# A change to a kernel

A Trainium2 kernel in Tile for eight cores. Each change is traced through the code before it is run; then its result is given, and at the end why.

## The inputs

From the reference program:

~~~python
kernel_name = 'mk_hybrid_d1_jaxref_r4_33d7ad'
~~~

The reference program's inputs, by name, type and shape, before any split over the cores:

~~~text
L0_attn_a_x: bfloat16 [8, 1024, 256]
L0_attn_a_wq: bfloat16 [256, 256]
L0_attn_a_bq: bfloat16 [256]
L0_attn_a_wk: bfloat16 [256, 256]
L0_attn_a_bk: bfloat16 [256]
L0_attn_a_wv: bfloat16 [256, 256]
L0_attn_a_bv: bfloat16 [256]
L0_attn_a_wo: bfloat16 [256, 256]
L0_attn_a_bo: bfloat16 [256]
L0_attn_a_w3d: bfloat16 [3, 256]
L0_attn_a_b3d: bfloat16 [3]
L0_attn_b_Wkqv: bfloat16 [16, 256, 48]
L0_attn_b_bkqv: bfloat16 [16, 48]
L0_ffn_W_r: bfloat16 [256, 256]
L0_ffn_W_k: bfloat16 [256, 256]
L0_ffn_W_v: bfloat16 [256, 256]
L0_ffn_mu_r: bfloat16 [256]
L0_ffn_mu_k: bfloat16 [256]
~~~

## The kernel

This version passes the check below.

~~~python
import concourse.bass as bass
import concourse.tile as tile
from concourse import mybir
F = mybir.ActivationFunctionType
A = mybir.AluOpType
AX = mybir.AxisListType
f32 = mybir.dt.float32
bf = mybir.dt.bfloat16
GROUPS = [list(range(8))]
EPS = 1e-5
LIMIT = 60.0
def input_shard_spec():
    return {"L0_attn_a_x": (("core_a", "core_b", "hbm"), None, None)}
class K:
    def __init__(self, tc, ins, outs):
        self.tc, self.nc, self.ins, self.outs = tc, tc.nc, ins, outs
    def dep(self, later, earlier, why="order"):
        self.tc.add_manual_dep(
            later.ins, earlier.ins.name,
            mybir.DependencyInfo(mybir.DependencyClass.NoSync, mybir.DependencyReason.DATA),
            reason=why)
    def cp(self, eng, out, in_):
        return self.nc.scalar.copy(out, in_) if eng == "a" else self.nc.vector.tensor_copy(out, in_)
    def load(self):
        nc, c, ins = self.nc, self.c, self.ins
        nc.scalar.preload_act_table_set("sqrt_and_others")
        x = ins["L0_attn_a_x"].rearrange("o (t p) d -> p (o t) d", p=128)
        self.x1 = c.tile([128, 8, 256], bf, name="x1")
        for b in range(4):
            nc.sync.dma_start(out=self.x1[:, 2 * b:2 * b + 2, :], in_=x[:, 2 * b:2 * b + 2, :])
        self.w3 = c.tile([3, 256], bf, name="w3")
        nc.gpsimd.dma_start(out=self.w3[:], in_=ins["L0_attn_a_w3d"][:, :])
        self.nat, self.cols = {}, {}
        def nat(n, key, eng):
            t = c.tile([128, 2, 256], bf, name="nat_" + n)
            eng.dma_start(out=t[:], in_=ins[key].rearrange("(c p) d -> p c d", p=128))
            self.nat[n] = t
        def col(n, key, eng):
            t = c.tile([128, 2], bf, name="col_" + n)
            eng.dma_start(out=t[:], in_=ins[key].rearrange("(c p) -> p c", p=128))
            self.cols[n] = t
        nat("wo", "L0_attn_a_wo", nc.scalar)
        nat("wv", "L0_attn_a_wv", nc.scalar)
        nat("wk", "L0_ffn_W_k", nc.scalar)
        nat("wr", "L0_ffn_W_r", nc.sync)
        nat("wz", "L0_ffn_W_v", nc.sync)
        col("muk", "L0_ffn_mu_k", nc.sync)
        col("mur", "L0_ffn_mu_r", nc.sync)
        col("bv", "L0_attn_a_bv", nc.sync)
        self.bo = c.tile([1, 256], bf, name="bo")
        nc.sync.dma_start(out=self.bo[:], in_=ins["L0_attn_a_bo"].rearrange("(o d) -> o d", o=1))
        self.wq_nat = c.tile([128, 2, 16, 48], bf, name="wq_nat")
        wsrc = ins["L0_attn_b_Wkqv"].rearrange("h (c p) f -> p c h f", p=128)
        for cc in range(2):
            nc.sync.dma_start(out=self.wq_nat[:, cc], in_=wsrc[:, cc])
        self.bk = c.tile([1, 16, 48], bf, name="bk")
        nc.sync.dma_start(out=self.bk[:], in_=ins["L0_attn_b_bkqv"].rearrange("(o h) f -> o h f", o=1))
    def consts(self):
        nc, c = self.nc, self.c
        self.ones = c.tile([128, 512], bf, name="ones")
        nc.vector.memset(self.ones[:], 1.0)
        idt = c.tile([128, 128], bf, name="idt")
        nc.vector.memset(idt[:], 1.0)
        nc.gpsimd.affine_select(idt[:], idt[:], pattern=[[1, 128]], compare_op=A.is_equal, fill=0.0,
                                base=0, channel_multiplier=-1)
        self.idt = idt
        self.mhalf = c.tile([128, 8], f32, name="mhalf")
        nc.vector.memset(self.mhalf[:], -0.5)
        self.negm = c.tile([128, 128], bf, name="negm")
        nc.vector.memset(self.negm[:], -1.0 / 256)
        self.RQ = c.tile([128, 8, 18], bf, name="RQ")
        self.RK = c.tile([128, 8, 18], bf, name="RK")
        nc.vector.memset(self.RQ[:], 1.0)
        nc.vector.memset(self.RK[:], 1.0)
        self.Vp = c.tile([128, 8, 257], bf, name="Vp")
        nc.vector.memset(self.Vp[:, :, 256:257], 1.0)
        self.rs1 = c.tile([128, 8], f32, name="rs1")
    def consts_late(self):
        nc, c = self.nc, self.c
        self.e0 = c.tile([128, 128], bf, name="e0")
        nc.gpsimd.memset(self.e0[:], 0.0)
        nc.gpsimd.memset(self.e0[0:1, :], 1.0)
        self.xnT = []
        for l in range(2):
            t = c.tile([128, 2, 1026], bf, name=f"xnT_f{l}")
            nc.gpsimd.memset(t[:, :, 0:2], 0.0)
            self.xnT.append(t)
        self.V = c.tile([128, 8, 16, 17], bf, name="V")
        nc.gpsimd.memset(self.V[:, :, :, 16:17], 1.0)
    def transposed(self, name):
        nc = self.nc
        src = self.nat[name]
        p = self.pm.tile([128, 2, 256], bf, tag="m", name="wT_ps")
        for dc in range(2):
            for cc in range(2):
                nc.tensor.transpose(p[:, cc, dc * 128:dc * 128 + 128], src[:, dc, cc * 128:cc * 128 + 128], self.idt[:])
        return p
    def weights_a(self):
        nc, c = self.nc, self.c
        p = self.pm.tile([128, 2, 4], bf, tag="m", name="w3_ps")
        for cc in range(2):
            nc.tensor.transpose(p[:, cc, 0:3], self.w3[:, cc * 128:cc * 128 + 128], self.idt[0:3, 0:3])
        w3T = c.tile([128, 2, 3], bf, name="w3T")
        nc.vector.tensor_copy(w3T[:], p[:, :, 0:3])
        p = self.pm.tile([128, 2, 3], f32, tag="m", name="w3c_ps")
        for cc in range(2):
            nc.tensor.matmul(p[:, cc, :], lhsT=self.idt[:], rhs=w3T[:, cc, :], start=True, stop=False)
            for c2 in range(2):
                nc.tensor.matmul(p[:, cc, :], lhsT=self.negm[:], rhs=w3T[:, c2, :], start=False, stop=c2 == 1)
        self.w3T = c.tile([128, 2, 3], bf, name="w3c")
        nc.vector.tensor_copy(self.w3T[:], p[:])
    def weights_vo1(self):
        nc, c = self.nc, self.c
        p = self.transposed("wo")
        self.woT = c.tile([128, 2, 256], bf, name="woT")
        nc.scalar.copy(self.woT[:], p[:])
    def weights_vo2(self):
        nc, c = self.nc, self.c
        woT = self.woT
        self.vo_ps = p = self.pm.tile([128, 2, 256], f32, tag="m", name="wvo_ps")
        for cc in range(2):
            for ec in range(2):
                nc.tensor.matmul(p[:, cc, :], lhsT=self.nat["wv"][:, ec, cc * 128:cc * 128 + 128], rhs=woT[:, ec, :],
                                 start=ec == 0, stop=ec == 1)
        self.wvo = c.tile([128, 2, 256], bf, name="wvo")
        nc.scalar.copy(self.wvo[:], p[:])
    def weights_vo3(self):
        nc, c = self.nc, self.c
        woT = self.woT
        for cc in range(2):
            p = self.pm.tile([128, 256], f32, tag="m", name="wvm_ps")
            nc.tensor.matmul(p[:], lhsT=self.idt[:], rhs=self.wvo[:, cc, :], start=True, stop=False)
            for c2 in range(2):
                nc.tensor.matmul(p[:], lhsT=self.negm[:], rhs=self.wvo[:, c2, :], start=False, stop=c2 == 1)
            if cc == 0:
                self.wvc = c.tile([128, 2, 256], bf, name="wvc")
            nc.scalar.copy(self.wvc[:, cc, :], p[:])
        pb = self.pm.tile([128, 256], f32, tag="m", name="ba_ps")
        bvb = c.tile([128, 2, 128], bf, name="bvb")
        nc.gpsimd.tensor_copy(bvb[:], self.cols["bv"][:, :, None].broadcast_to([128, 2, 128]))
        for ec in range(2):
            nc.tensor.matmul(pb[:], lhsT=bvb[:, ec, :], rhs=woT[:, ec, :], start=ec == 0, stop=False)
        nc.tensor.matmul(pb[:], lhsT=self.ones[0:1, 0:128], rhs=self.bo[:], start=False, stop=True)
        ba = c.tile([128, 256], f32, name="ba")
        nc.scalar.copy(ba[:], pb[:])
        self.ba = ba
    def x1bias(self, t):
        self.nc.gpsimd.tensor_tensor(self.x1b[:, t, :], self.x1[:, t, :], self.ba[:], A.add)
    def weights_ffn1(self, k):
        nc, c = self.nc, self.c
        n, mu = (("wk", "muk"), ("wr", "mur"))[k]
        m32 = c.tile([128, 2, 2], f32, name="mu_" + n)
        nc.gpsimd.tensor_copy(m32[:, 0, :], self.cols[mu][:])
        nc.gpsimd.tensor_scalar(m32[:, 1, :], self.cols[mu][:], -1.0, 1.0, A.mult, A.add)
        p = self.transposed(n)
        w = c.tile([128, 2, 2, 256], bf, name="fw_" + n)
        for s in range(2):
            for cc in range(2):
                nc.scalar.activation(w[:, s, cc, :], p[:, cc, :], F.Copy, scale=m32[:, s, cc:cc + 1])
        self.fw[n] = w
    def weights_ffn2(self):
        nc, c = self.nc, self.c
        p = self.transposed("wz")
        w = c.tile([128, 2, 256], bf, name="fw_wz")
        nc.scalar.activation(w[:], p[:], F.Copy, scale=0.5)
        self.fw["wz"] = w
    def weights_qkv(self):
        nc, c = self.nc, self.c
        self.wv_ = c.tile([128, 3, 2, 256], bf, name="wkqv")
        for f in range(3):
            for cc in range(2):
                nc.gpsimd.tensor_copy(self.wv_[:, f, cc].rearrange("p (h f) -> p h f", f=16),
                                      self.wq_nat[:, cc, :, 16 * f:16 * f + 16])
        self.bV = c.tile([128, 256], bf, name="bV")
        nc.gpsimd.memset(self.bV[:], 0.0)
        nc.gpsimd.tensor_copy(self.bV[0:1].rearrange("p (h f) -> p h f", f=16), self.bk[:, :, 32:48])
        bq = c.tile([1, 256], bf, name="bq")
        nc.gpsimd.tensor_copy(bq[:].rearrange("p (h f) -> p h f", f=16), self.bk[:, :, 16:32])
        pb = self.pm.tile([128, 2], f32, tag="m", name="bq_ps")
        for g in range(2):
            nc.tensor.matmul(pb[:, g:g + 1], lhsT=bq[:, 128 * g:128 * g + 128], rhs=self.e0[0:1, 0:1], start=True, stop=True)
        self.bQ = c.tile([128, 2], f32, name="bQ")
        nc.vector.tensor_scalar(self.bQ[:], pb[:], 0.25, None, A.mult)
    def head_masks(self):
        nc, c = self.nc, self.c
        ind = c.tile([128, 8], bf, name="ind")
        nc.gpsimd.memset(ind[:], 1.0)
        nc.gpsimd.affine_select(ind[:], ind[:], pattern=[[-16, 8]], compare_op=A.is_ge, fill=0.0, base=0,
                                channel_multiplier=1)
        nc.gpsimd.affine_select(ind[:], ind[:], pattern=[[16, 8]], compare_op=A.is_ge, fill=0.0, base=15,
                                channel_multiplier=-1)
        self.ind = ind
        self.ind4 = c.tile([128, 4], bf, name="ind4")
        nc.gpsimd.tensor_tensor(self.ind4[:], ind[:, 0:4], ind[:, 4:8], A.add)
    def head_masks2(self):
        nc, c = self.nc, self.c
        self.hm4 = c.tile([128, 4, 256], bf, name="hm4")
        nc.vector.tensor_copy(self.hm4[:], self.ind4[:, :, None].broadcast_to([128, 4, 256]))
    def head_masks3(self):
        nc, c = self.nc, self.c
        self.hm = c.tile([128, 8, 256], bf, name="hm")
        self.dep(nc.gpsimd.tensor_copy(self.hm[:], self.ind[:, :, None].broadcast_to([128, 8, 256])), self.lastpow)
    def clear_q(self, g, h):
        m = self.nc.gpsimd.memset(self.QT[:, g, h:h + 2, 256:512], 0.0)
        self.dep(m, self.gate)
    def stats(self, x, nt, rs=None):
        nc, w = self.nc, self.w
        st = w.tile([128, 2, 6], f32, tag="st", name="st")
        mv = w.tile([128, 2, 2], f32, tag="mv", name="mv")
        if rs is None:
            rs = w.tile([128, 2], f32, tag="rs", name="rs")
        ve = w.tile([128, 2], f32, tag="ve", name="ve")
        for t in range(nt):
            nc.vector.bn_stats(st[:, t, :], x[t])
        for t in range(nt):
            nc.vector.bn_aggr(mv[:, t, :], st[:, t, :])
        nc.vector.tensor_scalar(ve[:, 0:nt], mv[:, 0:nt, 1], EPS, None, A.add)
        self.lastpow = nc.gpsimd.tensor_tensor(rs[:, 0:nt], ve[:, 0:nt], self.mhalf[:, 0:nt], A.pow)
        return mv, rs
    def rawT(self, b):
        nc = self.nc
        p = self.pm.tile([128, 2, 256], bf, tag="m", name="xT_ps")
        for t in range(2):
            for cc in range(2):
                nc.tensor.transpose(p[:, cc, t * 128:t * 128 + 128], self.x1[:, 2 * b + t, cc * 128:cc * 128 + 128], self.idt[:])
        self.cp("a", self.aT[:, :, 256 * b:256 * b + 256], p[:])
    def pos(self):
        nc, w = self.nc, self.w
        nt = 8
        p = self.pm.tile([128, nt, 3], f32, tag="m", name="pos_ps")
        for t in range(nt):
            for cc in range(2):
                a = 128 * t
                nc.tensor.matmul(p[:, t, :], lhsT=self.aT[:, cc, a:a + 128], rhs=self.w3T[:, cc], start=cc == 0, stop=cc == 1)
        Q, R = self.RQ, self.RK
        Qv = Q[:, :, 0:12].rearrange("p t (a b j) -> p t a b j", a=2, b=2)
        Rv = R[:, :, 0:12].rearrange("p t (a b j) -> p t b a j", a=2, b=2)
        pr = w.tile([128, nt, 3], f32, tag="pr", name="pr")
        nc.vector.tensor_tensor(pr[:], p[:], self.rs1[:, :, None].broadcast_to([128, nt, 3]), A.mult)
        pb = pr[:, :, None, :].broadcast_to([128, nt, 2, 3])
        pt = w.tile([128, nt, 3], f32, tag="ptl", name="ptl")
        pq = w.tile([128, nt, 3], f32, tag="pq", name="pq")
        sv = w.tile([128, nt, 1], f32, tag="sv", name="sv")
        sr = w.tile([128, nt, 1], f32, tag="sr", name="sr")
        nc.vector.tensor_copy(Qv[:, :, 0], pb)
        nc.vector.tensor_tensor(Qv[:, :, 1], pb, Qv[:, :, 0], A.subtract)
        nc.vector.tensor_tensor(pt[:], Qv[:, :, 0, 0], Qv[:, :, 1, 0], A.add)
        nc.vector.tensor_scalar(Rv[:, :, 0], Qv[:, :, 0], -2.0, None, A.mult)
        nc.vector.tensor_tensor(pq[:], pt[:], pt[:], A.mult)
        nc.vector.tensor_scalar(Rv[:, :, 1], Qv[:, :, 1], -2.0, None, A.mult)
        nc.vector.reduce_sum(sv[:], pq[:], axis=AX.X)
        nc.vector.tensor_copy(Q[:, :, 12:13], sv[:])
        nc.vector.tensor_tensor(sr[:], sv[:], Q[:, :, 12:13], A.subtract)
        nc.vector.tensor_copy(Q[:, :, 13:14], sr[:])
        nc.vector.tensor_tensor(Q[:, :, 14:15], sr[:], Q[:, :, 13:14], A.subtract)
        nc.vector.tensor_copy(R[:, :, 15:18], Q[:, :, 12:15])
    def posT(self, b):
        nc = self.nc
        ps = self.pm.tile([18, 2, 256], bf, tag="m", name="posT_ps")
        for t in range(2):
            i = 2 * b + t
            nc.tensor.transpose(ps[:, 0, 128 * t:128 * t + 128], self.RQ[:, i], self.idt[:])
            nc.tensor.transpose(ps[:, 1, 128 * t:128 * t + 128], self.RK[:, i], self.idt[:])
        self.cp("d" if b % 2 == 0 else "a", self.RT[:, :, 256 * b:256 * b + 256], ps[:])
    def g_vproj(self, b, e):
        nc = self.nc
        p = self.pm.tile([128, 2, 256], f32, tag="m", name="vp_ps")
        for t in range(2):
            for cc in range(2):
                nc.tensor.matmul(p[:, t, :], lhsT=self.aT[:, cc, 256 * b + 128 * t:256 * b + 128 * t + 128],
                                 rhs=self.wvc[:, cc, :], start=cc == 0, stop=cc == 1)
        yield 1024, 0
        for t in range(2):
            i = 2 * b + t
            if e == "a":
                nc.scalar.activation(self.Vp[:, i, 0:256], p[:, t, :], F.Copy, scale=self.rs1[:, i:i + 1])
            else:
                nc.vector.tensor_scalar(self.Vp[:, i, 0:256], p[:, t, :], self.rs1[:, i:i + 1], None, A.mult)
        self.E(e, 662, 528)
    def dist(self, b):
        nc, w = self.nc, self.w
        n = 512 * b + 384
        d = self.c.tile([128, n], f32, name=f"dist{b}")
        out = []
        blocks = [(j, 256 * b, 256, 256 * j) for j in range(2 * b + 1)] + [(2 * b + 1, 256 * b + 128, 128, 256 * (2 * b + 1))]
        for lo in range(0, n, 1024):
            hi = min(n, lo + 1024)
            s = self.ps.tile([128, 1024], f32, tag="sc", name="sq_ps")
            for (j, q0, nq, off) in blocks:
                if lo <= off < hi:
                    nc.tensor.matmul(s[:, off - lo:off - lo + nq], lhsT=self.RT[:, 1, 128 * j:128 * j + 128],
                                     rhs=self.RT[:, 0, q0:q0 + nq], start=True, stop=True)
            nc.vector.tensor_scalar(d[:, lo:hi], s[:, 0:hi - lo], 0.0, None, A.max)
            out.append(nc.scalar.activation(d[:, lo:hi], d[:, lo:hi], F.Sqrt))
        self.d[b] = d
        return out
    def expa(self, b):
        nc = self.nc
        n = 512 * b + 384
        P = self.c.tile([128, n], bf, name=f"Pa{b}")
        out = [nc.scalar.activation(P[:], self.d[b][:], F.Exp, scale=-0.25)]
        for t in range(2):
            off = 256 * (2 * b) if t == 0 else 256 * (2 * b + 1)
            self.gate = nc.gpsimd.affine_select(P[:, off:off + 128], P[:, off:off + 128], pattern=[[1, 128]], compare_op=A.is_ge,
                                    fill=0.0, base=0, channel_multiplier=-1)
        self.Pa[b] = P
        return out
    def g_ava(self, i0, nt):
        nc, w = self.nc, self.w
        for i in range(i0, i0 + nt):
            b, t = i // 2, i % 2
            P = self.Pa[b]
            o = self.pm.tile([128, 257], f32, tag="m", name="oa_ps")
            for j in range(i + 1):
                off = 256 * j + 128 * t if j <= 2 * b else 256 * j
                nc.tensor.matmul(o[:], lhsT=P[:, off:off + 128], rhs=self.Vp[:, j, :], start=j == 0, stop=j == i)
                if j % 3 == 2 and j < i:
                    yield 768, 0
            yield 257 * (i % 3 + 1), 0
            rd = w.tile([128, 1], f32, tag="rd", name="rd")
            nc.vector.reciprocal(rd[:], o[:, 256:257])
            nc.vector.scalar_tensor_tensor(self.x2[:, i, :], o[:, 0:256], rd[:], self.x1b[:, i, :], A.mult, A.add)
            self.D(620)
    def D(self, ns, after=0.0):
        self.tD = max(self.tD, self.pe + 100, after) + ns + 50
        return self.tD
    def C(self, ns, after=0.0):
        self.tA = max(self.tA, self.pe + 120, after) + ns
        return self.tA
    def E(self, eng, d, a):
        return (self.C(a) if eng == "a" else self.D(d)) + 120
    def g_ln(self, x, nt, dst, e):
        ms = self.stats(x, nt)
        yield 0, self.D(480 * nt + 200) + 600 + 160 * nt
        nc, w = self.nc, self.w
        mv, rs = ms
        p = self.pm.tile([128, 2, 256], bf, tag="m", name="lnT_ps")
        xns = []
        for t in range(nt):
            xn = w.tile([128, 256], bf, tag="xn", name="xn")
            nc.vector.tensor_scalar(xn[:], x[t], mv[:, t, 0:1], rs[:, t:t + 1], A.subtract, A.mult)
            xns.append(xn)
        yield 0, self.D(256 * nt) + 100
        for t in range(nt):
            for cc in range(2):
                nc.tensor.transpose(p[:, cc, t * 128:t * 128 + 128], xns[t][:, cc * 128:cc * 128 + 128], self.idt[:])
        yield 256 * nt, 0
        self.cp(e, dst, p[:, :, 0:nt * 128])
        yield 0, self.E(e, 198 + 66 * nt, 478)
    def g_ffn(self, l, xin, xout, i0, nt, e):
        nc, w = self.nc, self.w
        T = self.xnT[l]
        n = nt * 128
        t0 = 2 + 128 * i0
        yield from self.g_ln([xin[:, i0 + t, :] for t in range(nt)], nt, T[:, :, t0:t0 + n], e)
        while self.shifted[l, "in"] < i0:
            yield 0, self.pe + 100
        self.shifted[l, "in"] = i0 + nt
        pk = self.pm.tile([128, 2, 256], f32, tag="m", name="k_ps")
        q = 0
        for m in range(2):
            for s in range(2):
                for cc in range(2):
                    nc.tensor.matmul(pk[:, m, 0:n], lhsT=self.fw["wk"][:, s, cc, 128 * m:128 * m + 128],
                                     rhs=T[:, cc, t0 - s:t0 - s + n], start=(s == 0 and cc == 0), stop=(s == 1 and cc == 1))
                    q += n
                    if q >= 768:
                        yield q, 0
                        q = 0
        kr = w.tile([128, 2, n], bf, tag="kr", name="kr")
        if e == "a":
            nc.scalar.activation(kr[:], pk[:, :, 0:n], F.Relu)
            r0 = self.C(51 + 0.833 * 2 * n)
        else:
            nc.vector.tensor_scalar(kr[:], pk[:, :, 0:n], 0.0, None, A.max)
        k2 = w.tile([128, 2, n], bf, tag="k2", name="k2")
        if e == "a" and nt == 1:
            nc.scalar.activation(k2[:], kr[:], F.Square)
            rk = self.C(264) + 200
        else:
            nc.vector.tensor_tensor(k2[:], kr[:], kr[:], A.mult)
            rk = self.D(335, r0 + 120 if e == "a" else self.D(598)) + 100
        pr = self.pm.tile([128, 2, 256], f32, tag="m", name="r_ps")
        for t in range(nt):
            for s in range(2):
                for cc in range(2):
                    a = t0 - s + 128 * t
                    nc.tensor.matmul(pr[:, t, :], lhsT=T[:, cc, a:a + 128], rhs=self.fw["wr"][:, s, cc, :],
                                     start=(s == 0 and cc == 0), stop=(s == 1 and cc == 1))
                    q += 256
                    if q >= 768:
                        yield q, 0
                        q = 0
        yield q, 0
        th = w.tile([128, nt, 256], bf, tag="th", name="th")
        act = nc.scalar.activation(th[:], pr[:, 0:nt, :], F.Tanh, scale=0.5)
        if l == 0:
            self.later.append(act)
        rt = self.C(478)
        yield 0, rk
        pv = self.pm.tile([128, 2, 256], f32, tag="m", name="v_ps")
        for t in range(nt):
            for m in range(2):
                nc.tensor.matmul(pv[:, t, :], lhsT=k2[:, m, 128 * t:128 * t + 128], rhs=self.fw["wz"][:, m, :],
                                 start=m == 0, stop=m == 1)
            yield 512, 0
        u = w.tile([128, nt, 256], bf, tag="u", name="u")
        nc.vector.scalar_tensor_tensor(u[:], th[:], 1.0, pv[:, 0:nt, :], A.add, A.mult)
        nc.vector.tensor_tensor(xout, u[:], xin[:, i0:i0 + nt, :], A.add)
        self.D(300 * nt + 168 * nt + 100, rt + 100)
    def g_qkv(self, i0, nt, e):
        nc = self.nc
        n = 128 * nt
        sl = slice(128 * i0, 128 * i0 + n)
        yield from self.g_ln([self.x3[:, i0 + t, :] for t in range(nt)], nt, self.bT[:, :, sl], e)
        wk, wq, wv = self.wv_[:, 0], self.wv_[:, 1], self.wv_[:, 2]
        pq = self.pm.tile([128, 2, 256], f32, tag="m", name="qq_ps")
        for g in range(2):
            for cc in range(2):
                nc.tensor.matmul(pq[:, g, 0:n], lhsT=wq[:, cc, 128 * g:128 * g + 128], rhs=self.bT[:, cc, sl],
                                 start=cc == 0, stop=cc == 1)
            yield 2 * n, 0
        q = self.qall[:, :, sl]
        for g in range(2):
            if e == "a" and g == 1:
                nc.scalar.activation(q[:, g, :], pq[:, g, 0:n], F.Identity, bias=self.bQ[:, g:g + 1], scale=0.25)
            else:
                nc.vector.tensor_scalar(q[:, g, :], pq[:, g, 0:n], 0.25, self.bQ[:, g:g + 1], A.mult, A.add)
        rq = self.D(2 * n + 130)
        s4 = slice(128 * (i0 - 4), 128 * (i0 - 4) + n)
        if i0 < 4:
            for g in range(2):
                nc.vector.tensor_tensor(self.QT4[:, g, :, sl], q[:, g][:, None, :].broadcast_to([128, 4, n]), self.hm4[:, :, 0:n], A.mult)
                rq = self.D(2.15 * n + 60)
        elif i0 < 6:
            for g in range(2):
                nc.vector.tensor_tensor(self.QT[:, g, :, s4], q[:, g][:, None, :].broadcast_to([128, 8, n]), self.hm[:, :, 0:n], A.mult)
                rq = self.D(4.3 * n + 60)
        else:
            for h in range(8):
                rows = slice(16 * h, 16 * h + 16)
                nc.sync.dma_start(out=self.QT[rows, :, h, s4], in_=q[rows, :, :])
            rq += 5500
        pk = self.pm.tile([128, 2, 256], f32, tag="m", name="kk_ps")
        for g in range(2):
            for cc in range(2):
                nc.tensor.matmul(pk[:, g, 0:n], lhsT=wk[:, cc, 128 * g:128 * g + 128], rhs=self.bT[:, cc, sl],
                                 start=cc == 0, stop=cc == 1)
            yield 2 * n, 0
        self.cp(e, self.KT[:, :, sl], pk[:, :, 0:n])
        rq = max(rq, self.E(e, 300 * nt, 51 + 214 * nt))
        p = self.pm.tile([128, 2, 256], f32, tag="m", name="vv_ps")
        for t in range(nt):
            a = 128 * (i0 + t)
            for cc in range(2):
                nc.tensor.matmul(p[:, t, :], lhsT=self.bT[:, cc, a:a + 128], rhs=wv[:, cc, :], start=cc == 0, stop=False)
            nc.tensor.matmul(p[:, t, :], lhsT=self.e0[:], rhs=self.bV[:], start=False, stop=True)
            yield 768, 0
        self.cp(e, self.V[:, i0:i0 + nt, :, 0:16], p[:, 0:nt].rearrange("p t (h f) -> p t h f", f=16))
        yield 0, max(rq, self.E(e, 300 * nt, 51 + 214 * nt)) + 100
    def g_layer1(self, i0, nt, e):
        b = i0 // 2
        if i0 % 2 == 0:
            yield from self.g_vproj(b, e)
            if b not in self.Pa:
                self.later.extend(self.expa(b))
            if b == 0:
                self.later.extend(self.expa(1) + self.expa(2))
                self.C(2107)
                self.weights_ffn1(1)
                self.weights_ffn2()
                self.run_pe(1024, 1024)
                self.C(1910)
            yield 0, self.C(430 * (b + 1)) + 850
            if b:
                self.x1bias(2 * b)
                self.x1bias(2 * b + 1)
        while any(k not in self.Pa for k in range(b + 1)):
            yield 0, self.pe + 100
        yield from self.g_ava(i0, nt)
        if i0 in (2, 4):
            for h in range(0, 8, 2):
                self.clear_q(i0 // 2 - 1, h)
        yield from self.g_ffn(0, self.x2, self.x3[:, i0:i0 + nt, :], i0, nt, e)
        if i0 == 2:
            self.head_masks3()
        yield from self.g_qkv(i0, nt, e)
        self.done.update(range(i0, i0 + nt))
    def steps(self):
        out = []
        for i in range(8):
            for g in range(2):
                for jj in range(i + 1):
                    out.append((i, i if jj == 0 else jj - 1, g))
        return out
    def score(self, st, rowtiled):
        i, j, g = st
        nc = self.nc
        qs, ks = slice(128 * i, 128 * i + 128), slice(128 * j, 128 * j + 128)
        s = self.ps.tile([128, 2, 512], f32, tag="sc", name="s_ps")
        if i >= 4:
            qs = slice(128 * (i - 4), 128 * (i - 4) + 128)
        if rowtiled or i < 4:
            for m in range(2):
                rows = slice(64 * m, 64 * m + 64)
                q = self.QT4[rows, g, :, qs] if i < 4 else self.QT[rows, g, 4 * m:4 * m + 4, qs]
                nc.tensor.matmul(s[:, m, :], lhsT=self.KT[rows, g, ks], rhs=q,
                                 start=True, stop=True, tile_position=(64 * m, 0))
            self.run_pe(0, 512, 535)
        else:
            for m in range(2):
                nc.tensor.matmul(s[:, m, :], lhsT=self.KT[:, g, ks], rhs=self.QT[:, g, 4 * m:4 * m + 4, qs],
                                 start=True, stop=True)
            self.run_pe(1024, 1024)
        return s
    def expb(self, st, s):
        i, j, g = st
        nc = self.nc
        p = self.pp.tile([128, 8, 128], bf, tag="p", name="p")
        nc.scalar.activation(p[:].rearrange("p h q -> p (h q)"), s[:].rearrange("p m n -> p (m n)"), F.Exp)
        if j == i:
            nc.gpsimd.affine_select(p[:], p[:], pattern=[[0, 8], [1, 128]], compare_op=A.is_ge, fill=0.0, base=0,
                                    channel_multiplier=-1)
        return p
    def avb(self, st, p):
        i, j, g = st
        nc, w = self.nc, self.w
        if self.avcnt.get(i, 0) == 0:
            self.av = self.pa.tile([128, 16, 17], f32, tag="av", name="av")
        n = self.avcnt.get(i, 0)
        self.avcnt[i] = n + 1
        total = 2 * (i + 1)
        av = self.av
        for q in range(8):
            h = 8 * g + q
            nc.tensor.matmul(av[:, h, :], lhsT=p[:, q, :], rhs=self.V[:, j, h, :],
                             start=n == 0 and q == 0, stop=n == total - 1 and q == 7, skip_group_check=True)
        if n == total - 1:
            rd = w.tile([128, 16], f32, tag="rdb", name="rdb")
            nc.vector.reciprocal(rd[:], av[:, :, 16])
            o = w.tile([128, 256], bf, tag="ob", name="ob")
            nc.vector.tensor_tensor(o[:].rearrange("p (h f) -> p h f", f=16), av[:, :, 0:16],
                                    rd[:, :, None].broadcast_to([128, 16, 16]), A.mult)
            nc.vector.tensor_tensor(self.x4[:, i, :], o[:], self.x3[:, i, :], A.add)
            self.D(1000)
            self.tiles_done.add(i)
    def g_out(self, cc, k, i0, nt):
        yield from self.g_ffn(1, self.x4, self.x5[k][:], i0, nt, "d")
        self.gather(cc, k, i0, nt)
    def run_pe(self, cols, count, ns=0.0):
        t0 = self.pe
        self.hist = [x for x in self.hist if x[0] > t0 - 3413]
        warm = sum(x[1] for x in self.hist) >= 3100
        self.pe += cols * (0.52 if warm else 0.84) + ns * (0.62 if warm else 1.0)
        self.hist.append((self.pe, count))
    def count(self):
        return sum(x[1] for x in self.hist if x[0] > self.pe - 3413)
    def dummy(self, out=None):
        if out is None:
            if self.fill is None:
                self.fill = self.ps.tile([128, 256], f32, tag="sc", name="fill")
            out = self.fill[:]
        self.nc.tensor.matmul(out, lhsT=self.idt[:], rhs=self.x1[:, 0, :], start=True, stop=True)
        self.run_pe(256, 256)
    def main(self, cc):
        self.done, self.tiles_done, self.avcnt, self.fill = set(), set(), {}, None
        steps = self.steps()
        self.pe = self.tA = self.tD = 0.0
        self.hist = []
        self.shifted = {(0, "in"): 0, (1, "in"): 0}
        work = [[self.g_layer1(i0, nt, "a" if i0 < 4 else "d"), 0.0, k]
                for k, (i0, nt) in enumerate(((0, 1), (1, 1), (2, 2), (4, 2), (6, 2)))]
        outs = list(enumerate(self.chunks))
        pend = []
        free = [0.0, 0.0]
        nexts = 0
        self.nb = 0
        while work or nexts < len(steps) or pend or outs:
            while outs and all(t in self.tiles_done for t in range(outs[0][1][0], sum(outs[0][1]))):
                k, (i0, nt) = outs.pop(0)
                work.append([self.g_out(cc, k, i0, nt), self.pe, 10 + k])
            cand = []
            if nexts < len(steps) and steps[nexts][0] in self.done:
                cand.append((free[0], 0, None))
            if pend:
                cand.append((min(x[0] for x in pend), 1, None))
            for it in work[:4]:
                cand.append((it[1], 2 + it[2], it))
            ready = [x for x in cand if x[0] <= self.pe]
            if not ready:
                t = min(x[0] for x in cand)
                if nexts == 0 and t - self.pe > 120 and self.count() < 3900:
                    self.dummy()
                else:
                    self.pe = t
                continue
            _, kind, it = min(ready, key=lambda x: x[1])
            if kind == 0:
                st = steps[nexts]
                nexts += 1
                if 7 in self.done:
                    if self.nb < 8:
                        self.bound_piece(self.nb)
                    elif self.nb == 8:
                        self.bound()
                    elif self.nb == 10:
                        self.bound_send(cc)
                    self.nb += 1
                if nexts == len(steps) - 4:
                    self.bound_read()
                sc = self.score(st, self.count() > 4000)
                self.tA = max(self.tA, self.pe + 150) + 904
                free = [free[1], self.tA + 120]
                p = self.expb(st, sc)
                pend.append([self.tA + (1300 if st[0] == st[1] else 120), st, p])
            elif kind == 1:
                x = min(pend, key=lambda x: x[0])
                pend.remove(x)
                self.avb(x[1], x[2])
                self.run_pe(0, 136, 230)
            else:
                try:
                    cols, after = next(it[0])
                    if cols:
                        self.run_pe(cols, cols)
                    it[1] = after
                except StopIteration:
                    work.remove(it)
        loads, (self.unsafe,) = self.nc.values_load_multi_w_load_instructions(self.fi[0:1, 0:1], min_val=0, max_val=128)
        for x in loads:
            if x.ins.engine == mybir.EngineType.SP:
                self.dep(x, self.stored)
    def bound_piece(self, k):
        nc = self.nc
        src, sl = (self.qall, self.KT)[k // 4], slice(256 * (k % 4), 256 * (k % 4) + 256)
        nc.vector.reduce_max(self.mx[:, k // 4, :, k % 4:k % 4 + 1], src[:, :, sl], axis=AX.X, apply_absolute_value=True)
    def bound(self):
        nc, w = self.nc, self.w
        m = w.tile([128, 2, 2, 1], f32, tag="mxa", name="mxa")
        nc.vector.reduce_max(m[:], self.mx[:], axis=AX.X)
        pr = w.tile([128, 2], bf, tag="mxp", name="mxp")
        nc.vector.tensor_tensor(pr[:], m[:, 0, :, 0], m[:, 1, :, 0], A.mult)
        self.mxp = pr
        self.bd = self.c.tile([128, 8, 16], bf, name="bd")
        self.dep(nc.gpsimd.tensor_copy(self.bd[:], self.hm[:, :, 0:16]), self.lastpow)
    def bound_send(self, cc):
        nc, w = self.nc, self.w
        p = self.pm.tile([128, 2], f32, tag="m", name="bnd_ps")
        nc.tensor.matmul(p[:], lhsT=self.bd[:].rearrange("p h f -> p (h f)"), rhs=self.mxp[:], start=True, stop=True)
        nc.vector.tensor_scalar(self.flag[:], p[:], LIMIT, None, A.is_gt)
        recv = cc.sems[len(self.chunks)]
        inc = cc.remote_dma_broadcast_einops(self.flags[:], self.flag[:], remote_sem=recv, repeat="R p f -> S p R f")
        cc.wait_inc(recv, inc, acquire=[self.flags[:]])
    def bound_read(self):
        nc, c = self.nc, self.c
        p = self.pm.tile([1, 16], f32, tag="m", name="flg_ps")
        nc.tensor.matmul(p[:], lhsT=self.ones[:, 0:1], rhs=self.flags[:].rearrange("p r f -> p (r f)"), start=True, stop=True)
        f = c.tile([1, 1], f32, name="flg")
        nc.vector.reduce_max(f[:], p[:], axis=AX.X)
        self.fi = c.tile([1, 1], mybir.dt.int32, name="fi")
        nc.vector.tensor_copy(self.fi[:], f[:])
    def safe_tile(self, i):
        nc, w = self.nc, self.w
        n = 128 * i + 128
        av = self.pa.tile([128, 16, 17], f32, tag="av", name="avs")
        for h in range(16):
            g, hh = h // 8, h % 8
            s = self.ps.tile([128, 1024], f32, tag="sc", name="ss_ps")
            for lo in range(0, n, 512):
                hi = min(n, lo + 512)
                if i < 4:
                    m = hh // 4
                    rows = slice(64 * m, 64 * m + 64)
                    nc.tensor.matmul(s[:, lo:hi], lhsT=self.QT4[rows, g, hh % 4, 128 * i:n], rhs=self.KT[rows, g, lo:hi],
                                     start=True, stop=True, tile_position=(64 * m, 0))
                else:
                    nc.tensor.matmul(s[:, lo:hi], lhsT=self.QT[:, g, hh, 128 * (i - 4):n - 512], rhs=self.KT[:, g, lo:hi],
                                     start=True, stop=True)
            sb = self.d[3]
            nc.vector.tensor_copy(sb[:, 0:n], s[:, 0:n])
            nc.gpsimd.affine_select(sb[:, 128 * i:n], sb[:, 128 * i:n], pattern=[[-1, 128]], compare_op=A.is_ge,
                                    fill=-3e38, base=0, channel_multiplier=1)
            m = w.tile([128, 1], f32, tag="sm", name="sm")
            nc.vector.reduce_max(m[:], sb[:, 0:n], axis=AX.X, negate=True)
            pb = self.Pa[3]
            nc.scalar.activation(pb[:, 0:n], sb[:, 0:n], F.Exp, bias=m[:])
            pt = self.pm.tile([128, 1024], bf, tag="m", name="spT_ps")
            for j in range(i + 1):
                nc.tensor.transpose(pt[:, 128 * j:128 * j + 128], pb[:, 128 * j:128 * j + 128], self.idt[:])
            pT = self.Pa[2]
            nc.scalar.copy(pT[:, 0:n], pt[:, 0:n])
            for j in range(i + 1):
                nc.tensor.matmul(av[:, h, :], lhsT=pT[:, 128 * j:128 * j + 128], rhs=self.V[:, j, h, :],
                                 start=h == 0 and j == 0, stop=h == 15 and j == i, skip_group_check=True)
        rd = w.tile([128, 16], f32, tag="rdb", name="rds")
        nc.vector.reciprocal(rd[:], av[:, :, 16])
        o = w.tile([128, 256], bf, tag="ob", name="os")
        nc.vector.tensor_tensor(o[:].rearrange("p (h f) -> p h f", f=16), av[:, :, 0:16],
                                rd[:, :, None].broadcast_to([128, 16, 16]), A.mult)
        nc.vector.tensor_tensor(self.x4[:, i, :], o[:], self.x3[:, i, :], A.add)
    def safe(self):
        nc, tc = self.nc, self.tc
        self.shifted[1, "in"] = 0
        for i in range(8):
            self.safe_tile(i)
        with tc.collective(replica_groups=GROUPS, shared_outs=[self.again[:]], sems=1) as cc:
            for b in range(4):
                for _ in self.g_ffn(1, self.x4, self.x5s[:, 2 * b:2 * b + 2, :], 2 * b, 2, "d"):
                    pass
            inc = cc.remote_dma_broadcast_einops(self.again[:], self.x5s[:].rearrange("p t d -> p (t d)"),
                                                 remote_sem=cc.sems[0], repeat="R p f -> S p R f")
            cc.wait_inc(cc.sems[0], inc, acquire=[self.again[:]])
            o = self.outs[0].rearrange("b (t p) d -> p b t d", p=128)
            for t in range(8):
                nc.sync.dma_start(out=o[:, :, t, :], in_=self.again[:, :, 256 * t:256 * t + 256])
    def gather(self, cc, idx, i0, nt):
        nc = self.nc
        recv = cc.sems[idx]
        ev = self.every[idx]
        x5 = self.x5[idx]
        inc = cc.remote_dma_broadcast_einops(ev[:], x5[:].rearrange("p t d -> p (t d)"), remote_sem=recv,
                                             repeat="R p f -> S p R f")
        cc.wait_inc(recv, inc, acquire=[ev[:]])
        o = self.outs[0].rearrange("b (t p) d -> p b t d", p=128)
        for t in range(nt):
            self.stored = nc.sync.dma_start(out=o[:, :, i0 + t, :], in_=ev[:, :, 256 * t:256 * t + 256])
    def run(self):
        tc, nc = self.tc, self.nc
        with tc.tile_pool(name="c", bufs=1) as self.c, tc.tile_pool(name="w", bufs=3) as self.w, \
                tc.tile_pool(name="pp", bufs=4) as self.pp, \
                tc.tile_pool(name="ps", bufs=2, space=bass.MemoryType.PSUM) as self.ps, \
                tc.tile_pool(name="pa", bufs=1, space=bass.MemoryType.PSUM) as self.pa, \
                tc.tile_pool(name="pm", bufs=3, space=bass.MemoryType.PSUM) as self.pm:
            c = self.c
            self.load()
            self.consts()
            self.aT = c.tile([128, 2, 1024], bf, name="aT")
            self.bT = c.tile([128, 2, 1024], bf, name="bT")
            self.RT = c.tile([18, 2, 1024], bf, name="RT")
            self.x1b = c.tile([128, 8, 256], bf, name="x1b")
            self.x2 = self.x1b
            self.x3 = c.tile([128, 8, 256], bf, name="x3")
            self.x4 = c.tile([128, 8, 256], bf, name="x4")
            self.KT = c.tile([128, 2, 1024], bf, name="KT")
            self.QT = c.tile([128, 2, 8, 512], bf, name="QT")
            self.QT4 = c.tile([128, 2, 4, 512], bf, name="QT4")
            self.d, self.Pa, self.fw = {}, {}, {}
            self.chunks = chunks = [(0, 2), (2, 2), (4, 2), (6, 1), (7, 1)]
            self.x5 = [c.tile([128, nt, 256], bf, name=f"x5_{k}") for k, (_, nt) in enumerate(chunks)]
            self.qall = c.tile([128, 2, 1024], bf, name="qall")
            self.mx = c.tile([128, 2, 2, 4], f32, name="mx")
            self.flag = c.tile([128, 2], bf, name="flag")
            self.flags = c.tile([128, 8, 2], bf, name="flags")
            self.x5s = self.x1
            self.again = nc.dram_tensor("again", [128, 8, 2048], bf)
            self.every = [c.tile([128, 8, nt * 256], bf, name=f"every{k}") for k, (_, nt) in enumerate(chunks)]
            sqs = []
            xs = [[self.x1[:, 2 * b + t, :] for t in range(2)] for b in range(4)]
            rs = [self.rs1[:, 2 * b:2 * b + 2] for b in range(4)]
            with tc.manual_schedule():
                fill = self.ps.tile([128, 512], f32, tag="sc", name="fill0")
                def dummies(n):
                    for _ in range(n):
                        nc.tensor.matmul(fill[:], lhsT=self.ones[:, 0:128], rhs=self.ones[:], start=True, stop=True)
                dummies(4)
                self.stats(xs[0], 2, rs[0])
                self.rawT(0)
                self.rawT(1)
                self.stats(xs[1], 2, rs[1])
                self.weights_a()
                self.rawT(2)
                self.rawT(3)
                for b in range(2, 4):
                    self.stats(xs[b], 2, rs[b])
                self.head_masks()
                self.pos()
                self.weights_vo1()
                dummies(2)
                self.weights_vo2()
                self.weights_ffn1(0)
                self.weights_vo3()
                dummies(2)
                for b in range(4):
                    self.posT(b)
                self.consts_late()
                self.x1bias(0)
                self.x1bias(1)
                for b in range(4):
                    sqs += self.dist(b)
                self.head_masks2()
                self.weights_qkv()
            self.later = []
            E = mybir.EngineType
            with tc.collective(replica_groups=GROUPS, shared_outs=[e[:] for e in self.every] + [self.flags[:]],
                               sems=len(chunks) + 1) as cc:
                with tc.manual_schedule(engines={E.PE, E.Activation}):
                    self.main(cc)
                for t in self.later:
                    for q in sqs:
                        self.dep(t, q)
            with tc.If(self.unsafe > 0):
                self.safe()
def kernel(tc, ins, outs):
    K(tc, ins, outs).run()
~~~

## The check

Each version is built for the chip and then run in the instruction-level simulator with its race detector on. The run must end, and the outputs must be finite and agree with the reference within bounds. A version can fail by a data race, a semaphore race, a deadlock, NaN or inf, wrong values, a read of memory that it has not written, or a refusal by the build. The simulator fills memory that was never written with NaN and refuses most reads of bytes that still belong to an earlier tile. Tile gives a tile its slot at its first write; tiles of one tag take their slots in the order in which the code first writes them, while other ready work may be reordered; a deadlock over slots is found when the kernel is built.

## Change 1, to the kernel above

~~~diff
--- before.py
+++ after.py
@@ -793,7 +793,7 @@
             E = mybir.EngineType
             with tc.collective(replica_groups=GROUPS, shared_outs=[e[:] for e in self.every] + [self.flags[:]],
                                sems=len(chunks) + 1) as cc:
-                with tc.manual_schedule(engines={E.PE, E.Activation}):
+                with tc.manual_schedule(engines={E.PE, E.Activation, E.DVE}):
                     self.main(cc)
                 for t in self.later:
                     for q in sqs:
~~~

### Trace

1. The diff has one hunk. `tc.manual_schedule(engines={E.PE, E.Activation})` around `self.main(cc)` becomes `{E.PE, E.Activation, E.DVE}`. No operand, shape, bank, tag or semaphore constant changes. What changes is that every `nc.vector` instruction emitted in `main` joins PE and ACT in code order. Touched indirectly are the `w` tags (`bufs=3`) that DVE writes or frees: `st`, `mv`, `rs`, `ve`, `xn`, `kr`, `k2`, `th`, `u`, `rd`, `rdb`, `ob`, `mxa`, `mxp`. So are the PSUM tags that DVE evacuates: `pm` (3 slots) and `pa` (1 slot).

2. Legality and space: the set gains a member of `E = mybir.EngineType`. The earlier block `with tc.manual_schedule():` names no engines and already contains DVE work. No new tile appears, so sizes stay put.

3. Data order: are any semaphores lost? None is hand-written on DVE. The Trainium skill (VectorE) warns that same-engine order does not make a read-after-write safe. Here, though, `bn_stats` to `bn_aggr`, or `reciprocal` to `scalar_tensor_tensor`, are tracked tile accesses, and the manual marking removes no dependency. No unordered pair arises from this line.

4. The danger is a cycle. With three engines in code order, each data edge runs from earlier code to later code, and so do the manual edges, among them:
   - `head_masks3` depends on `self.lastpow`, already emitted.
   - `clear_q` depends on `self.gate`, set in `expa`.
   - `later` depends on `sqs`, from the previous block.
   - The SP load depends on `self.stored`.

   None points forward. Only a slot wait can point forward, when a tile is first written in code while tiles whose last readers come later in code hold every slot of its tag.

5. Tags with no yield between first write and last read, and with no more tiles live at once in such a stretch than the tag has slots, cannot point forward. `st` and `ve` live and die inside `stats`. `rd` is written and read back to back in `g_ava`. `kr` is read by the next instruction, `u` by the next add, and `rdb` and `ob` inside the last `avb`. These close.

6. `mv` and `rs` live from `stats` over `yield 0, self.D(480 * nt + 200) + 600 + 160 * nt` to the `xn` write. A fourth `bn_aggr` ahead of the first reader would stop DVE in front of its own release. `work[:4]` permits four generators, so is four reached? First trips: generator 0 has one AV matmul (257 columns) and generator 1 has two. Generator 2 must first pass vproj, the wait with +850, and seven AV matmuls, about 1800 columns or 1 to 1.5 µs. Generator 3 has eleven. For nt=1 the modelled window is roughly 1.6 µs, so 0 and 1 tend to leave before 3 arrives. Output generators start one finished tile group at a time. Three looks reachable; four does not show, though the full timeline cannot be replayed by hand.

7. `xn` is tighter: nt=2 takes two slots, held until the transposes after `yield 0, self.D(256 * nt) + 100`. Generators 2 and 3, or 4 and an output, could ask for four slots of three. Then DVE stops at the second `xn` of B until A's first transposes. Is that a cycle? Only if PE, before those transposes, needs a DVE result emitted after B's `xn`. A's window is about 0.8 µs and A has the smaller kind, so it resumes soon. PE work in between is mainly scores and AVs fed by ACT, or B's own transposes. B's transposes do depend on the blocked `xn`, but they wait for B's later time, normally after A's. The block then drains.

8. PSUM: could a stalled DVE hold `pm` or `pa`? The `pa` reuse waits for `reciprocal` and the multiply emitted in the final `avb`, before the next `av` is first written. A `pm` tile is evacuated in code before its generator writes another. PE is already ordered in the passing kernel, where a fourth live `pm` tile in code order would stop PE too if each of the three tiles holding slots had remaining matmuls behind the blocked write. That bounds it independently of DVE order.

9. `k2` and `th` cross yields up to the `pv` matmuls and `u`. Four generators would have to be in that phase together. `th` is written by ACT in code order already; `k2` on DVE is the new exposure, and it again needs four at once. `bound_piece` reads `qall` and `KT` only after `7 in self.done`, so those writes are earlier in code.

10. Weighing: arithmetic and addresses are unchanged, and races gain no opening. The one credible failure is a build-time deadlock through a forward slot wait on `xn`, `mv` or `k2`. The riskiest access is the second `xn` write of an overlapping `g_ln`. It is closed by A's transposes following `yield 0, self.D(256 * nt) + 100`, with no DVE-fed PE work evident between. The forecast is a pass, with deadlock as the remainder.

Verdict before the run: it passes the check (chance of passing: 70 in 100).

### Result

The version deadlocked.

~~~text
concourse.bass_interp.DeadlockException: Deadlock detected!
Tile xn_1205 (needed by I-1206, InstTensorScalarPtr from kernel.py::341) is waiting for a slot of tag 'xn' (without tag= or offset=, a tile's tag is its name) of pool 'w' (bufs=3); all of that tag's slots are held by xn_1198, xn_1200, xn_1203.
Tile lnT_ps_1197 (needed by I-1272, InstMatmult from kernel.py::346) is waiting for a slot of tag 'm' of pool 'pm' (bufs=3); all of that tag's slots are held by kk_ps_1245, qq_ps_1228, vv_ps_1264.
If the tiles on a line above must be live at the same time, raise bufs= for their tag or give some of them another tag.
Core 0, ins I-1241, InstTensorScalarPtr from kernel.py::428 deadlocked waiting for instruction I-1206, InstTensorScalarPtr from kernel.py::341 to start in instruction I-1241
Core 0, ins I-1242, InstTensorScalarPtr from kernel.py::428 deadlocked waiting for instruction I-1241, InstTensorScalarPtr from kernel.py::428 to start in instruction I-1242
Core 0, ins I-1243, InstTensorTensor from kernel.py::437 deadlocked waiting for instruction I-1241, InstTensorScalarPtr from kernel.py::428 to complete in instruction I-1243
Core 0, ins I-1243, InstTensorTensor from kernel.py::437 deadlocked waiting for instruction I-1242, InstTensorScalarPtr from kernel.py::428 to start in instruction I-1243
Core 0, ins I-1244, InstTensorTensor from kernel.py::437 deadlocked waiting for instruction I-1243, InstTensorTensor from kernel.py::437 to start in instruction I-1244
Core 0, ins I-1259, InstReciprocal from kernel.py::540 deadlocked waiting for instruction I-1244, InstTensorTensor from kernel.py::437 to start in instruction I-1259
Core 0, ins I-1261, InstTensorTensor from kernel.py::542 deadlocked waiting for instruction I-1259, InstReciprocal from kernel.py::540 to complete in instruction I-1261
Core 0, ins I-1262, InstTensorTensor from kernel.py::544 deadlocked waiting for instruction I-1261, InstTensorTensor from kernel.py::542 to complete in instruction I-1262
[cut]
~~~

## Trying a fix

Step 7 names the right slot wait but wrongly lets it drain. Tag `xn` has three slots. Two `g_ln` calls with `nt=2` write `xn` one after the other: xn_1198, xn_1200 and xn_1203 hold the slots, and xn_1205 stops I-1206. Adding `E.DVE` puts I-1241 and I-1242, the `q` scaling that reads qq_ps_1228, behind I-1206. The transposes that free the first call's pair start, likely, at I-1272. That instruction needs a `pm` slot for lnT_ps_1197, but qq_ps_1228, kk_ps_1245 and vv_ps_1264 hold all three. The cycle closes through PSUM. The message is cut after I-1262. A repair can let overlapping `g_ln` calls hold both their tiles. A tag per `t` does this where the shortage arises, without enlarging the other `w` tags or the full PSUM.

~~~diff
--- before.py
+++ after.py
@@ -338,5 +338,5 @@
         xns = []
         for t in range(nt):
-            xn = w.tile([128, 256], bf, tag="xn", name="xn")
+            xn = w.tile([128, 256], bf, tag=f"xn{t}", name="xn")
             nc.vector.tensor_scalar(xn[:], x[t], mv[:, t, 0:1], rs[:, t:t + 1], A.subtract, A.mult)
             xns.append(xn)
~~~

Each `g_ln` takes at most one slot of `xn0` and one of `xn1`, so three calls can overlap, and I-1206 no longer waits for I-1272. The cost is three more 512-byte slots per partition, 1536 bytes, against an estimated 10 KiB free. Four calls in the window at once would still block, as would four live `mv`, `rs` or `k2`. A later PSUM wait behind DVE order may also have been hidden, which is the main remainder. Chance of passing: 77 in 100.

The patched version passed the check.

The run confirms that tags `xn0` and `xn1`, three slots each, cure the deadlock for the check with `E.DVE` kept; the patched version was not run on a chip. No order is added and no overlap lost; the price is 1536 bytes of SBUF per partition. The pass does not show that `mv`, `rs` and `k2` would hold four live generators, which `work[:4]` permits. Those tags would be the next to widen.

## Why change 1 failed

The rule that decides the case comes from the code and the message: on an engine kept in code order, a first write may not wait for a slot whose release depends, through any chain, on a later instruction of that engine. Before the change DVE was outside the set, so the `q` evacuations could go ahead of the waiting `xn` write, free a `pm` slot and let the transposes run.

On a chip. The build stops while the instructions are being ordered, so no program exists and nothing reaches a chip.

The trace in hindsight. Step 7 had the right tag and the right question, then closed it with "A has the smaller kind, so it resumes soon". That compares A only with B. `min(ready, key=lambda x: x[1])` lets a third generator run first, by a lower kind or while A's modelled time has not come.

Step 8 made the miss final: "That bounds it independently of DVE order" is false, because with `e` "d" the `g_qkv` tiles are freed by DVE instructions. The test that evacuation precedes the same generator's next `pm` write leaves out another generator's blocked DVE write ahead of it. `lnT_ps` is also first written after the yields, at its transposes, so its slot is requested late.

Step 7 looked for a DVE result that PE needs before A's transposes, not for a slot that the transposes themselves need, and step 10 repeats "no DVE-fed PE work evident between". A PE slot wait on a DVE release is the missing edge. Following the three `g_qkv` tiles to their readers would have shown it.

To carry over. When another engine is fixed to code order, take each tag whose tiles stay live across a generator's yield, count the slots that overlapping generators can hold, and trace the release through other pools too: a transpose may wait for a PSUM slot that only a later instruction of the blocked engine frees.
